# A change to a kernel

A Trainium2 kernel in raw Bass. Each change is traced through the code before it is run; then its result is given, and at the end why.

## The inputs

From the reference program:

~~~python
kernel_name = 'mk_lm_tower_d1_tok_ids2048_r4_fe0bb3'
~~~

The reference program's inputs, by name, type and shape:

~~~text
x: int32 [2, 1024]
L0_tok_hot_token_ids: int32 [8000]
L0_tok_hot_emb_w: float32 [8000, 512]
L0_tok_cold_emb_w: float32 [24000, 128]
L0_tok_proj_w: float32 [512, 128]
L0_attn_w_project: float32 [1536, 512]
L0_attn_w_out: float32 [512, 512]
L0_ffn_Wr: float32 [16, 512]
L0_ffn_bias: float32 [16]
L0_ffn_Wg: float32 [16, 512, 256]
L0_ffn_Wu: float32 [16, 512, 256]
L0_ffn_Wd: float32 [16, 256, 512]
L0_ffn_sWg: float32 [512, 256]
L0_ffn_sWu: float32 [512, 256]
L0_ffn_sWd: float32 [256, 512]
~~~

## The kernel

This version passes the check below. Parts that the changes do not touch are left out, as marked.

~~~python
from contextlib import ExitStack
import concourse.bass as bass
from concourse import mybir
F32 = mybir.dt.float32
F32R = mybir.dt.float32r
BF16 = mybir.dt.bfloat16
I32 = mybir.dt.int32
U32 = mybir.dt.uint32
ALU = mybir.AluOpType
ACT = mybir.ActivationFunctionType
AX = mybir.AxisListType
P = 128
VOCAB, NUM_HOT, NUM_COLD = 32000, 8000, 24000
BATCH, SEQ, D = 2, 1024, 512
T = BATCH * SEQ
NT = T // P
KC = D // P
LATENT = 128
HEADS, HD = 16, 32
GROUPS, GH = HEADS // 4, 4
ATT_SCALE = float(HD) ** -0.5
QT = SEQ // P
LN_EPS = 1e-5
E, TOPK, FF = 16, 2, 256
W_EPS = 1e-9
HI = VOCAB // 256
HOT_P, HOT_C = 125, 64
SKIP = 100000.0
TILES = TOPK * T // P + E - 1
WRING = 4
LAG = 4
SPLIT0 = 5
SLOT_RING = 6
# ... lines 34 to 40 stand in the diff
        self.eng, self.sem, self.n = eng, sem, start
    def __call__(self, ins):
        ins.then_inc(self.sem, 1)
        self.n = self.n + 1
        self.eng.wait_ge(self.sem, self.n)
def build(nc, a, out):
    ctx = ExitStack()
    with ctx:
        def sb(name, shape, dt=F32, where=ctx):
            return where.enter_context(nc.sbuf_tensor(name, shape, dt))
        def sem(name):
            return ctx.enter_context(nc.semaphore(name))
        ident = sb("ident", [P, P])
        ident_bf = sb("ident_bf", [P, P], BF16)
        tri_bf = sb("tri_bf", [P, P], BF16)
        ones_bf = sb("ones_bf", [P, P], BF16)
        mask_bf = sb("mask_bf", [P, P], BF16)
        iota_bf = sb("iota_bf", [P, 256], BF16)
        half_neg = sb("half_neg", [P, 1])
        iota_e = sb("iota_e", [P, E])
        iota_p128 = sb("iota_p128", [P, T // P])
        iota_j = sb("iota_j", [P, TILES])
        iota_f = sb("iota_f", [P, P])
        tok_no1 = sb("tok_no1", [P, NT])
        upto_e = sb("upto_e", [P, E, E])
        psum = ctx.enter_context(nc.psum_tensor("psum", [P, 8, 512], F32))
        def bank(i, n=1):
            return psum[:, i:i + n, :].rearrange("p a n -> p (a n)")
        xn2_dram = nc.dram_tensor("xn2_scratch", [T, D], F32, kind="Internal").ap()
        h_dram = nc.dram_tensor("h_scratch", [T, D], F32, kind="Internal").ap()
        xnT = sb("xnT", [P, KC, T])
# ... lines 72 to 106 left out
        projT = tk("projT", [LATENT, D])
        hot_all = tk("hot_all", [P, NT, D])
# ... lines 109 to 112 left out
        stats = tk("stats", [P, 2, 6])
        mv = tk("mv", [P, 2, 2])
        rstd = tk("rstd", [P, 2])
        xn = tk("xn", [P, 2, D])
        tok_ctx.close()
        attnT = sb("attnT", [P, GROUPS * T])
        att_ctx = ExitStack()
        ak = lambda name, shape, dt=F32: sb(name, shape, dt, att_ctx)
        w_unit = ak("w_unit", [P, KC, 3 * P])
        full = ak("full", [P, 2, 512])
        part_hi = ak("part_hi", [P, 2, SEQ], F32R)
        part_lo = ak("part_lo", [P, 2, SEQ], F32R)
        q_stack, k_stack, v_unit = [], [], []
        for b in range(BATCH):
            v_unit.append(ak(f"v_unit{b}", [P, QT, P]))
            q_stack.append(ak(f"q_stack{b}", [P, GH, SEQ], F32R))
            k_stack.append(ak(f"k_stack{b}", [P, GH, SEQ], F32R))
        nmax = ak("nmax", [P, 4])
        probs = [ak(f"probs{i}", [P, SEQ]) for i in range(PSLOTS)]
        probsT = [ak("probsT0", [P, GH, SEQ - P]), ak("probsT1", [P, GH, SEQ])]
        z_sum = ak("z_sum", [P, 2, GH])
        z_rec = ak("z_rec", [P, 2, GH])
        z_inv = ak("z_inv", [P, 2, GH, HD])
        z_rows = ak("z_rows", [P, 2, P])
        att_ctx.close()
        acc = sb("acc", [P, NT, D])
        op_ctx = ExitStack()
        wo_hi = sb("wo_hi", [P, KC, D], F32R, op_ctx)
        wo_lo = sb("wo_lo", [P, KC, D], F32R, op_ctx)
        at_hi = sb("at_hi", [P, 2, D], F32R, op_ctx)
# ... lines 143 to 154 stand in the diff
        wr = sb("wr", [P, KC, E])
        bias = sb("bias", [P, E])
        xn2 = sb("xn2", [P, 2, D])
        stats2 = sb("stats2", [P, 2, 6])
        mv2 = sb("mv2", [P, 2, 2])
        rstd2 = sb("rstd2", [P, 2])
        ws_hi = sb("ws_hi", [P, KC + 2, D], F32R)
        ws_lo = sb("ws_lo", [P, KC + 2, D], F32R)
        w_dn = sb("w_dn", [P, WRING, 2, D])
        ws_full = w_dn[:, :, :, :].rearrange("p s k n -> p (s k) n")
        xs_hi = sb("xs_hi", [P, 2, D], F32R)
        xs_lo = sb("xs_lo", [P, 2, D], F32R)
        gs_hi = sb("gs_hi", [P, 2, FF], F32R)
        gs_lo = sb("gs_lo", [P, 2, FF], F32R)
        logits = sb("logits", [P, NT, E])
        row_red = sb("row_red", [P, NT])
        probs_e = sb("probs_e", [P, NT, E])
        top_v = sb("top_v", [P, NT, 8])
        top_i = sb("top_i", [P, NT, 8], U32)
        top_f = sb("top_f", [P, NT, TOPK])
        w_sum = sb("w_sum", [P, NT])
        w_top = sb("w_top", [P, NT, TOPK])
        oh_e = sb("oh_e", [P, TOPK, NT, E])
        oh_any = sb("oh_any", [P, NT, E], BF16)
        count_e = sb("count_e", [P, E])
        tiles_e = sb("tiles_e", [P, E])
        tiles_to = sb("tiles_to", [P, E])
        tiles_to_i = sb("tiles_to_i", [P, E], I32)
        base_e = sb("base_e", [P, E])
        pos_all = sb("pos_all", [P, NT, E])
        pos_pick = sb("pos_pick", [P, NT, E])
# ... lines 186 to 189 left out
        tile_e = sb("tile_e", [P, TILES])
        tile_e_i = sb("tile_e_i", [P, TILES], I32)
        slot_hi = sb("slot_hi", [P, SLOT_RING, 2, TILES])
        slot_f = sb("slot_f", [P, TILES])
        slot_tok = sb("slot_tok", [P, TILES], I32)
        slot_w = sb("slot_w", [P, TILES])
        slot_pad = sb("slot_pad", [P, TILES])
        slot_out = sb("slot_out", [P, TILES], I32)
# ... lines 198 to 205 left out
        s_athi = sem("attention_tile_high_ready")
        s_atlo = sem("attention_tile_low_ready")
        s_rtw = sem("router_weights_loaded")
        s_hl = [sem(f"h_loaded{i}") for i in range(NT)]
        s_sw = sem("shared_weights_loaded")
        s_wshi = sem("shared_weights_high_ready")
        s_wslo = sem("shared_weights_low_ready")
        s_xshi = sem("shared_rows_high_ready")
        s_xslo = sem("shared_rows_low_ready")
        s_gshi = sem("shared_gated_high_ready")
        s_op = sem("output_projected")
        s_acc = sem("residual_ready")
        s_var2 = sem("variance2_ready")
        s_rstd2 = sem("rstd2_ready")
        s_xn2 = sem("xn2_ready")
        s_xst = [sem(f"xn2_stored{i}") for i in range(2)]
        s_x2T = sem("xn2_turned")
        s_x2C = sem("xn2T_ready")
        s_lg = sem("logits_summed")
        s_lgc = sem("logits_copied")
        s_shift = sem("logits_shifted")
        s_exp = sem("router_exp_ready")
        s_oh = sem("choices_ready")
        s_rank = sem("ranks_summed")
        s_slot = sem("slot_onehots_ready")
        s_slotm = sem("slot_matmuls_done")
        s_plan = sem("plan_ready")
        s_gu = sem("gate_up_ready")
        s_silu = sem("silu_ready")
        s_gated = sem("gated_ready")
        s_gT = sem("gated_turned")
# ... lines 237 to 243 stand in the diff
        s_wr = sem("expert_weights_ready")
        s_yadd = sem("y_added")
        s_pad = sem("spare_rows_stored")
        s_out = sem("out_stored")
        s_w = sem("unit_weights_loaded")
        s_fill = sem("projection_ready")
        s_fact = sem("projection_copied_by_act")
        s_fdve = sem("projection_copied_by_dve")
        s_hi = sem("high_parts_ready")
        s_lo = sem("low_parts_ready")
        s_stack = [sem(f"stacks_loaded{b}") for b in range(BATCH)]
        s_S = sem("scores_ready")
        s_M = sem("row_max_ready")
        s_E = sem("probs_ready")
        s_T = sem("probs_turned")
        s_Ca = sem("probsT_copied_by_act")
        s_Cd = sem("probsT_copied_by_dve")
        s_Zr = sem("z_reciprocal_ready")
        s_Z = sem("z_inverse_ready")
        s_PV = sem("heads_summed")
        s_ZR = sem("z_rows_ready")
        s_AT = sem("attnT_ready")
        s_in = sem("ids_loaded")
        s_proj = sem("projT_loaded")
        s_const = sem("constants_ready")
        s_pool = sem("pool_step")
        s_dve = sem("dve_step")
        s_act = sem("act_step")
        s_ohhi = sem("hot_onehot_hi_ready")
        s_ohlo = sem("hot_onehot_lo_ready")
        s_row = sem("hot_row_part_ready")
        s_chunk = sem("even_chunk_part_ready")
        s_chunk_act = sem("odd_chunk_part_ready")
        s_table = sem("table_summed")
        s_seen = sem("seen_counted")
        s_zero = sem("gather_buffers_zeroed")
        s_zeros = sem("zero_row_ready")
        s_base = sem("base_summed")
        s_tab = sem("tables_ready")
        s_toh = sem("token_onehot_ready")
        s_tohT = sem("token_onehot_turned")
        s_tohC = sem("token_onehot_copied")
# ... lines 286 to 292 stand in the diff
        s_cvec = sem("cold_projected")
        s_h = sem("h_ready")
        s_hst = sem("h_stored")
        s_var = sem("variance_ready")
        s_rstd = sem("rstd_ready")
        s_xn = sem("xn_ready")
        s_xT = sem("xn_turned")
        s_xC = sem("xnT_ready")
        block = ctx.enter_context(nc.Block())
        BATCHES = 4
        PER = NT // BATCHES
        HEAD = 16
        STACKED = 16 * 8 * GH
        STEPS = QT * GH
        FILLS = 6
        def turned_banks(i):
            return 1 if i < 4 else 2
        def copier(i, h, k):
            return "dve" if k else "act"
        banks = [(i, h, k) for i in range(QT) for h in range(GH) for k in range(turned_banks(i))]
        UB = len(banks)
        UCOPY = {e: sum(copier(*x) == e for x in banks) for e in ("act", "dve")}
        def bank_no(i, h, k):
            return banks.index((i, h, k))
        def copies(e, upto):
            return sum(copier(*x) == e for x in banks[:upto])
        def wait_bank_free(pe, u, n):
            m = n - 2
            x = banks[m % UB]
            v = u if m >= 0 else u - 1
            e = copier(*x)
            pe.wait_ge(s_Ca if e == "act" else s_Cd, HEAD + v * UCOPY[e] + copies(e, m % UB + 1))
        def load_w(sp, g):
            sp.dma_start(w_unit[:, :, :], a["wqkv"][g] if isinstance(g, int) else
                         a["wqkv"][bass.ds(g, 1), :, :, :].rearrange("o p k n -> (o p) k n")).then_inc(s_w, 16)
        def stack(sp, u, b, sides=(0, 1), first=False):
            if not first:
                sp.wait_ge(s_S, HEAD + (u - 1) * STEPS)
            for side in sides:
                st = (q_stack, k_stack)[side][b]
                sp.wait_ge(s_lo, HEAD + 4 * u + 2 * side + 2)
                for r in range(4):
                    low = r % 2 if side == 0 else r // 2
                    src = part_lo if low else part_hi
                    for h in range(GH):
                        sp.dma_start(st[32 * r:32 * r + 32, h, :].bitcast(F32),
                                     src[32 * h:32 * h + 32, side, :].bitcast(F32)).then_inc(s_stack[b], 16)
        def att_sp(sp):
# ... lines 341 to 346 left out
            with sp.Fori(0, GROUPS - 1) as g:
# ... lines 348 to 351 left out
        def split_part(pool, u, b, side, half, loaded):
            c = slice(half * 512, half * 512 + 512)
            pool.wait_ge(s_fact if side == 0 else s_fdve, HEAD + 3 * u + half + 1)
            if loaded is not None:
                pool.wait_ge(s_stack[1 - b], loaded)
            passed(pool)
            pool.tensor_copy(part_hi[:, side, c], full[:, side, :]).then_inc(s_hi, 1)
            pool.wait_ge(s_hi, HEAD + 4 * u + 2 * side + half + 1)
            pool.tensor_tensor(part_lo[:, side, c], full[:, side, :],
                               part_hi[:, side, c].bitcast(F32), ALU.subtract).then_inc(s_lo, 1)
        def att_pool(pool):
            def split(u, b, loaded):
                for side in range(2):
                    for half in range(2):
                        split_part(pool, u, b, side, half, loaded)
# ... lines 367 to 370 left out
            with pool.Fori(0, GROUPS - 1) as g:
                group(g, False)
            group(GROUPS - 1, True)
        def fill_evac(eng, who, u, f, b):
            src = bank(7)
            n = HEAD + FILLS * u + f + 1
            if f in (0, 1) and who == "act":
                eng.wait_ge(s_fill, n)
                eng.wait_ge(s_lo, HEAD + 4 * u + (f if f else -2))
                eng.activation(full[:, 0, :], src, ACT.Copy, scale=-ATT_SCALE).then_inc(s_fact, 1)
# ... lines 381 to 392 left out
        def fill_piece(pe, u, b, f, k, loads):
# ... lines 394 to 397 left out
            if f < 4:
                side, half = f // 2, f % 2
                t0 = b * SEQ + half * 512
                mm = pe.matmul(bank(7), w_unit[:, k, side * P:(side + 1) * P], xnT[:, k, t0:t0 + 512],
                               start=(k == 0), stop=(k == KC - 1), skip_group_check=True)
            else:
                t0 = b * SEQ + ((f - 4) * 4 + k) * P
                for c in range(KC):
                    mm = pe.matmul(bank(7)[:, k * P:(k + 1) * P], xnT[:, c, t0:t0 + P],
                                   w_unit[:, c, 2 * P:3 * P], start=(c == 0), stop=(c == KC - 1))
            if k == KC - 1:
                mm.then_inc(s_fill, 1)
        def att_pe(pe):
            def scores(u, b, n):
# ... lines 412 to 415 left out
                for c0 in range(0, (i + 1) * P, 512):
                    c1 = min(max((i + 1) * P, c0 + 256), c0 + 512)
                    own = c0 <= i * P < c1
                    mm = pe.matmul(dst[:, c0:c1], qs, k_stack[b][:, h, c0:c1], start=True, stop=not own)
                    if own:
                        mm = pe.matmul(dst[:, i * P:(i + 1) * P], ident_bf[:, :], mask_bf[:, :], start=False,
                                       stop=True)
                mm.then_inc(s_S, 1)
            def turn(u, n):
                i, h = n // GH, n % GH
                pe.wait_ge(s_E, HEAD + u * STEPS + n + 1)
                for k in range(turned_banks(i)):
                    m = bank_no(i, h, k)
                    wait_bank_free(pe, u, m)
                    for j in range(4 * k, min(4 * k + 4, i + 1)):
                        mm = pe.transpose(bank(4 + m % 2)[:, (j - 4 * k) * P:(j - 4 * k + 1) * P],
                                          probs[n % PSLOTS][:, j * P:(j + 1) * P], ident[:, :])
                    mm.then_inc(s_T, 1)
            def heads(u, b, i):
# ... lines 435 to 443 left out
                pe.transpose(bank(6)[:, P:2 * P], z_inv[:, i % 2, :, :].rearrange("p h d -> p (h d)"),
                             ident[:, :]).then_inc(s_PV, 1)
# ... lines 446 to 469 left out
            with pe.Fori(0, GROUPS - 1) as g:
# ... lines 471 to 490 left out
        def att_act(act):
            def exp(u, n):
# ... lines 493 to 500 left out
                act.activation(probs[n % PSLOTS][:, 0:(i + 1) * P], bank(2 * (n % 2), 2)[:, 0:(i + 1) * P], ACT.Exp,
                               bias=nmax[:, n % 4:n % 4 + 1], scale=-1.0,
# ... lines 503 to 522 left out
            with act.Fori(0, GROUPS - 1) as g:
# ... lines 524 to 530 left out
        def att_dve(dve):
# ... lines 532 to 544 left out
            def normalize(u, b, i, g):
                dve.wait_ge(s_ZR, HEAD + u * QT + i + 1)
                dst = attnT[:, bass.ds(g * T + (b * SEQ + i * P), P)]
                dve.tensor_tensor(dst, bank(6)[:, 0:P], z_rows[:, i % 2, :], ALU.mult).then_inc(s_AT, 1)
            def unit(u, b, g, pg, nxt):
                for n in range(STEPS):
# ... lines 551 to 555 left out
                    elif pg is not None:
                        copy_turned(dve, "dve", u - 1, STEPS + n - 2)
                    if n % GH == 0:
                        if n:
                            z_invert(u, n // GH - 1)
                        elif pg is not None:
                            z_invert(u - 1, QT - 1)
                    if n % GH == 3:
                        if n > GH:
                            normalize(u, b, n // GH - 1, g)
                        elif pg is not None:
                            normalize(u - 1, 1 - b, QT - 1, pg)
            unit(0, 0, 0, None, True)
            with dve.Fori(0, GROUPS - 1) as g:
# ... lines 570 to 584 left out
        LAST = TILES - 1
        SHARED = NT
# ... lines 587 to 589 left out
        def moe_sp(sp):
# ... lines 591 to 608 left out
            for c in range(NT):
                sp.wait_ge(s_xn2, c + 1)
                sp.dma_start(xn2_dram[c * P:(c + 1) * P, :], xn2[:, c % 2, :]).then_inc(s_xst[c % 2], 16)
            def load(e, s):
                src_gu = a["wgu"][bass.ds(e, 1), :, :, :].rearrange("o p k n -> (o p) k n")
                src_dn = a["wd"][bass.ds(e, 1), :, :, :].rearrange("o p k n -> (o p) k n")
# ... lines 615 to 630 left out
            sp.dma_start(out[T:T + P, :], acc[:, 0, :]).then_inc(s_pad, 16)
            sp.wait_ge(s_plan, PLANNED)
            with sp.Fori(1, E // WRING) as m:
                for s in range(WRING):
                    done = sp.value_load(tiles_to_i[0:1, bass.ds(WRING * m + (s - WRING), 1)], min_val=0,
                                         max_val=TILES)
                    sp.wait_ge(s_y, done + SHARED)
                    load(WRING * m + s, s)
                    ready(m, s)
            sp.wait_ge(s_yadd, 16 * TILES)
        def moe_pool(pool):
# ... lines 642 to 647 left out
            def split_weights(c):
                w = (KC + 2) * D // NT
                part = lambda x: x.rearrange("p k n -> p (k n)")[:, c * w:(c + 1) * w]
                if c == 0:
                    pool.wait_ge(s_sw, 32)
                pool.tensor_copy(part(ws_hi[:, :, :]), part(ws_full[:, 0:KC + 2, :])).then_inc(s_wshi, 1)
                pool.wait_ge(s_wshi, c + 1)
                pool.tensor_tensor(part(ws_lo[:, :, :]), part(ws_full[:, 0:KC + 2, :]),
                                   part(ws_hi[:, :, :]).bitcast(F32), ALU.subtract).then_inc(s_wslo, 1)
            def split_rows(c):
                s = c % 2
                src = xnT[:, :, c * P:(c + 1) * P]
                pool.wait_ge(s_x2C, c + 1)
                if c >= 2:
                    pool.wait_ge(s_gu, c - 1)
                hi = xs_hi[:, s, :].rearrange("p (k n) -> p k n", k=KC)
                lo = xs_lo[:, s, :].rearrange("p (k n) -> p k n", k=KC)
                pool.tensor_copy(hi, src).then_inc(s_xshi, 1)
                pool.wait_ge(s_xshi, c + 1)
                pool.tensor_tensor(lo, src, hi.bitcast(F32), ALU.subtract).then_inc(s_xslo, 1)
            for c in range(NT):
                pool.wait_ge(s_var2, c + 1)
                if c >= 2:
                    pool.wait_ge(s_xn2, c - 1)
                pool.tensor_tensor(rstd2[:, c % 2:c % 2 + 1], mv2[:, c % 2, 1:2], half_neg[:, :],
                                   ALU.pow).then_inc(s_rstd2, 1)
                if 0 <= c - SPLIT0 < NT // 2:
                    split_weights(2 * (c - SPLIT0))
                    split_weights(2 * (c - SPLIT0) + 1)
                if c in (NT - 3, NT - 2):
                    split_rows(c - NT + 3)
            for c in range(2, NT):
# ... lines 680 to 694 stand in the diff
                pool.wait_ge(s_yc, j + 1)
                if j >= 1:
                    pool.wait_ge(s_yadd, 16 * j)
# ... lines 698 to 704 stand in the diff
            pool.wait_ge(s_out, 16 * NT)
            pool.wait_ge(s_pad, 16)
            passed(pool)
            for j in range(TILES):
                add(j)
                if j + GATHER_AHEAD < TILES:
                    gather(j + GATHER_AHEAD)
        def moe_act(act):
            def router_exp(q):
                r = slice(q * (NT // 2), (q + 1) * (NT // 2))
                act.wait_ge(s_shift, q + 1)
                act.activation(probs_e[:, r, :], logits[:, r, :], ACT.Exp).then_inc(s_exp, 1)
            def attention_high(c):
                if c >= 2:
                    act.wait_ge(s_op, c - 1)
                act.copy(at_hi[:, c % 2, :].rearrange("p (g n) -> p g n", g=GROUPS),
                         attn_tile(c)).then_inc(s_athi, 1)
            act.wait_ge(s_AT, ATT_DONE)
            for c in range(4):
                attention_high(c)
            for c in range(NT):
                act.wait_ge(s_x2T, c + 1)
                act.copy(xnT[:, :, c * P:(c + 1) * P],
                         bank(2 + c % 2).rearrange("p (k n) -> p k n", k=KC)).then_inc(s_x2C, 1)
                if c + 4 < NT:
                    attention_high(c + 4)
                if c == NT // 2 + 2:
                    router_exp(0)
            router_exp(1)
            def silu(n, p):
                act.wait_ge(s_gu, n + 1)
                if not isinstance(n, int) or n >= 2:
                    act.wait_ge(s_gated, n - 1)
                act.activation(silu_g[:, p, :], bank(2 + p)[:, 0:FF], ACT.Silu).then_inc(s_silu, 1)
            def turn_copy(n, p):
                act.wait_ge(s_gT, n + 1)
                if not isinstance(n, int) or n >= 2:
                    act.wait_ge(s_y, n - 1)
                act.copy(gated_T[:, p, :], bank(4 + p)[:, 0:FF]).then_inc(s_gC, 1)
            def turn_high(n):
                act.wait_ge(s_gT, n + 1)
                if n >= 2:
                    act.wait_ge(s_y, n - 1)
                act.copy(gs_hi[:, n % 2, :], bank(4 + n % 2)[:, 0:FF]).then_inc(s_gshi, 1)
            for n in range(SHARED):
# ... lines 750 to 781 stand in the diff
                s = c % 2
                dve.wait_ge(s_op, c + 1)
                dve.wait_ge(s_hl[c], 16)
                step(dve.tensor_tensor(acc[:, c, :], acc[:, c, :], bank(s), ALU.add))
                step(dve.bn_stats(stats2[:, s, :], acc[:, c, :]))
                step(dve.bn_aggr(mv2[:, s, :], stats2[:, s, :]))
                dve.tensor_scalar(mv2[:, s, 1:2], mv2[:, s, 1:2], LN_EPS, None, ALU.add).then_inc(s_var2, 1)
            def norm2(c):
                s = c % 2
                dve.wait_ge(s_rstd2, c + 1)
                if c >= 2:
                    dve.wait_ge(s_x2T, c - 1)
                    dve.wait_ge(s_xst[s], 16 * (c // 2))
                dve.tensor_scalar(xn2[:, s, :], acc[:, c, :], mv2[:, s, 0:1], rstd2[:, s:s + 1],
                                  ALU.subtract, ALU.mult).then_inc(s_xn2, 1)
            def logit(c):
                dve.wait_ge(s_lg, c + 1)
                if c == 0:
                    dve.wait_ge(s_rtw, 32)
                dve.tensor_tensor(logits[:, c, :], bank(4 + c % 2)[:, 0:E], bias[:, :], ALU.add).then_inc(s_lgc, 1)
            def over_e(x, tiles=NT):
                return x.unsqueeze(2).to_broadcast([P, tiles, E])
            def half_tiles(q):
                return slice(q * (NT // 2), (q + 1) * (NT // 2))
            def router_shift(q):
                r = half_tiles(q)
                dve.wait_ge(s_lgc, (q + 1) * (NT // 2))
                step(dve.tensor_reduce(row_red[:, r], logits[:, r, :], AX.X, ALU.max))
                dve.tensor_tensor(logits[:, r, :], logits[:, r, :], over_e(row_red[:, r], NT // 2),
                                  ALU.subtract).then_inc(s_shift, 1)
# ... lines 812 to 845 left out
            def weights():
# ... lines 847 to 852 left out
                for k in range(TOPK):
                    step(dve.tensor_tensor(oh_e[:, k, :, :], iota_e[:, :].unsqueeze(1).to_broadcast([P, NT, E]),
                                           over_e(top_f[:, :, k]), ALU.is_equal))
                dve.tensor_tensor(oh_any[:, :, :], oh_e[:, 0, :, :], oh_e[:, 1, :, :], ALU.add).then_inc(s_oh, 1)
            def places():
                dve.wait_ge(s_rank, 1)
                step(dve.tensor_copy(count_e[:, :], bank(0)[:, NT * E:NT * E + E]))
                ee = [P, E, E]
# ... lines 861 to 870 left out
            def choice_places():
                rank = bank(0)[:, 0:NT * E].rearrange("p (c e) -> p c e", e=E)
                step(dve.tensor_tensor(pos_all[:, :, :], rank, base_e[:, :].unsqueeze(1).to_broadcast([P, NT, E]),
# ... lines 874 to 881 left out
            def tile_experts():
                je = [P, TILES, E]
# ... lines 884 to 886 left out
                dve.tensor_scalar(tile_e_i[:, :], tile_e[:, :], float(E - 1), None, ALU.min).then_inc(s_plan, 1)
# ... lines 888 to 898 left out
            def slot_tokens():
                dve.wait_ge(s_slotm, TOPK * NT)
                dve.tensor_copy(slot_w[:, :], bank(1)[:, TILES:2 * TILES]).then_inc(s_plan, 1)
                step(dve.tensor_scalar(slot_f[:, :], bank(1)[:, 0:TILES], -1.0, None, ALU.add))
                dve.tensor_scalar(slot_tok[:, :], slot_f[:, :], 0.0, None, ALU.max).then_inc(s_plan, 1)
                step(dve.tensor_scalar(pad_row[:, :], tok_no1[:, 0:1], float(T), None, ALU.add))
                step(dve.tensor_scalar(slot_pad[:, :], slot_f[:, :], 0.0, pad_row[:, :], ALU.is_lt, ALU.mult))
                dve.tensor_tensor(slot_out[:, :], slot_pad[:, :], slot_f[:, :], ALU.add).then_inc(s_plan, 1)
            def gate(n, p):
                dve.wait_ge(s_silu, n + 1)
                if not isinstance(n, int) or n >= 2:
# ... lines 910 to 912 left out
            def turn_low(n):
                dve.wait_ge(s_gshi, n + 1)
                dve.tensor_tensor(gs_lo[:, n % 2, :], bank(4 + n % 2)[:, 0:FF], gs_hi[:, n % 2, :].bitcast(F32),
                                  ALU.subtract).then_inc(s_gC, 1)
            def shared_add(c):
                dve.wait_ge(s_y, c + 1)
# ... lines 919 to 921 left out
            for n in range(SHARED):
# ... lines 923 to 944 left out
            def row_copy(m, s, first):
                dve.wait_ge(s_xT2, 2 * m + (s + 1))
                if not first:
                    dve.wait_ge(s_gu, SHARED + 2 * m + (s - 1))
                dve.tensor_copy(x_T[:, s, :], bank(s)).then_inc(s_xC2, 1)
            shared_add(SHARED - 2)
            row_copy(0, 0, True)
            turn_low(SHARED - 1)
            row_copy(0, 1, True)
            shared_add(SHARED - 1)
            gate(SHARED, 0)
            with dve.Fori(1, TILES // 2) as m:
                row_copy(m, 0, False)
                gate(SHARED + 2 * m - 1, 1)
                row_copy(m, 1, False)
                gate(SHARED + 2 * m, 0)
            row_copy(TILES // 2, 0, False)
            gate(SHARED + LAST - 1, 1)
            gate(SHARED + LAST, 0)
        def moe_pe(pe):
            def shared_gate_up(n, k0, k1):
                p = n % 2
                if k0 == 0:
                    pe.wait_ge(s_xslo, n + 1)
                    if n >= 2:
                        pe.wait_ge(s_gated, n - 1)
                for k in range(k0, k1):
                    for t, (x, w) in enumerate(((xs_hi, ws_hi), (xs_lo, ws_hi), (xs_hi, ws_lo))):
                        mm = pe.matmul(bank(2 + p), x[:, p, k * P:(k + 1) * P], w[:, k, :],
                                       start=(k == 0 and t == 0), stop=(k == KC - 1 and t == 2),
                                       skip_group_check=True)
                if k1 == KC:
                    mm.then_inc(s_gu, 1)
            pe.wait_ge(s_AT, ATT_DONE)
            pe.wait_ge(s_wolo, KC)
            for c in range(NT + 3):
                if c < NT:
# ... lines 982 to 984 left out
                    for g in range(GROUPS):
                        for t, (x, w) in enumerate(((at_hi, wo_hi), (at_lo, wo_hi), (at_hi, wo_lo))):
                            mm = pe.matmul(bank(c % 2), x[:, c % 2, g * P:(g + 1) * P], w[:, g, :],
                                           start=(g == 0 and t == 0), stop=(g == GROUPS - 1 and t == 2))
                    mm.then_inc(s_op, 1)
                if 2 <= c <= NT + 1:
# ... lines 991 to 994 left out
                    for k in range(KC):
                        mm = pe.transpose(bank(2 + t % 2)[:, k * P:(k + 1) * P], xn2[:, t % 2, k * P:(k + 1) * P],
                                          ident[:, :])
                    mm.then_inc(s_x2T, 1)
# ... lines 999 to 1002 left out
                if c >= 3:
# ... lines 1004 to 1009 left out
                    for k in range(KC):
                        mm = pe.matmul(bank(4 + t % 2)[:, 0:E], xnT[:, k, t * P:(t + 1) * P], wr[:, k, :],
                                       start=(k == 0), stop=(k == KC - 1))
                    mm.then_inc(s_lg, 1)
            def ranks():
# ... lines 1015 to 1017 left out
                pe.matmul(b[:, 0:NT * E], tri_bf[:, :], flat, start=True, stop=False, skip_group_check=True)
                for c in range(NT):
                    if c < NT - 1:
                        pe.matmul(b[:, (c + 1) * E:NT * E].rearrange("p (c e) -> p c e", e=E), ones_bf[:, :],
                                  oh_any[:, c, :].unsqueeze(1).to_broadcast([P, NT - 1 - c, E]),
                                  start=False, stop=False, skip_group_check=True)
                    mm = pe.matmul(b[:, NT * E:NT * E + E], ones_bf[:, :], oh_any[:, c, :], start=False,
                                   stop=(c == NT - 1), skip_group_check=True)
                mm.then_inc(s_rank, 1)
            def slots(n0, n1):
                for n in range(n0, n1):
                    pe.wait_ge(s_slot, 3 * n + 3)
                    pe.matmul(bank(1)[:, 0:2 * TILES], slot_lo[:, n % SLOT_RING, :],
                              slot_hi[:, n % SLOT_RING, :, :].rearrange("p a n -> p (a n)"), start=(n == 0),
                              stop=(n == TOPK * NT - 1), skip_group_check=True).then_inc(s_slotm, 1)
            def gate_up(n, p, k0, k1, lhs, rhs):
                if k0 == 0 and (not isinstance(n, int) or n >= 2):
                    pe.wait_ge(s_gated, n - 1)
                for k in range(k0, k1):
                    mm = pe.matmul(bank(2 + p), lhs(k), rhs(k), start=(k == 0), stop=(k == KC - 1),
                                   skip_group_check=True)
                if k1 == KC:
                    mm.then_inc(s_gu, 1)
            def turn_gated(n, p):
                pe.wait_ge(s_gated, n + 1)
                if not isinstance(n, int) or n >= 2:
                    pe.wait_ge(s_gC, n - 1)
                for k in range(2):
                    mm = pe.transpose(bank(4 + p)[:, k * P:(k + 1) * P], gated[:, p, k * P:(k + 1) * P], ident[:, :])
                mm.then_inc(s_gT, 1)
            def shared_down(n):
                p = n % 2
                pe.wait_ge(s_gC, n + 1)
                if n >= 2:
                    pe.wait_ge(s_acc, n - 1)
                for k in range(2):
                    for t, (g, w) in enumerate(((gs_hi, ws_hi), (gs_lo, ws_hi), (gs_hi, ws_lo))):
                        mm = pe.matmul(bank(6 + p), g[:, p, k * P:(k + 1) * P], w[:, KC + k, :],
                                       start=(k == 0 and t == 0), stop=(k == 1 and t == 2))
                mm.then_inc(s_y, 1)
            for n in range(SHARED):
                if n:
                    shared_gate_up(n, 0, 2)
                    turn_gated(n - 1, (n - 1) % 2)
                    shared_gate_up(n, 2, KC)
                if n >= 1:
                    shared_down(n - 1)
                if n == 3:
# ... lines 1066 to 1102 stand in the diff
                for k in range(2):
                    mm = pe.matmul(bank(6 + p), gated_T[:, p, k * P:(k + 1) * P],
                                   w_dn[:, bass.ds(half, 1), k, :].rearrange("p o n -> p (o n)"), start=(k == 0),
# ... lines 1106 to 1122 stand in the diff
            sp.dma_start(tok_ids[:, :], a["tok_ids"]).then_inc(s_in, 16)
            sp.dma_start(projT[:, :], a["projT"]).then_inc(s_proj, 16)
            sp.wait_ge(s_zeros, 1)
            per = NT // ZERO_PARTS
            for k in range(ZERO_PARTS):
                sp.dma_start(hot_all[:, k * per:(k + 1) * per, :],
                             xn[:, 0, :].unsqueeze(1).to_broadcast([P, per, D])).then_inc(s_zero, 16)
            sp.dma_start(cold_all[:, :, :],
                         xn[:, 0, 0:LATENT].unsqueeze(1).to_broadcast([P, NT, LATENT])).then_inc(s_zero, 16)
            sp.wait_ge(s_table, 1)
            load_w(sp, 0)
            for c in range(NT):
                sp.wait_ge(s_h, c + 1)
                sp.dma_start(h_dram[c * P:(c + 1) * P, :], hot_vec[c][:, :]).then_inc(s_hst, 16)
                if c == NT - LAG:
                    stack(sp, 0, 0, (0,), first=True)
            stack(sp, 0, 0, (1,), first=True)
            att_sp(sp)
            moe_sp(sp)
        @block.gpsimd
        def _(pool):
            for s in (s_lo, s_hi):
                pool.sem_inc(s, HEAD)
            pool.memset(xn[:, 0, :], 0.0).then_inc(s_zeros, 1)
            for m, v in ((ident, 0.0), (ident_bf, 0.0), (tri_bf, 1.0), (mask_bf, 0.0)):
                pool.memset(m[:, :], v).then_inc(s_pool, 1)
            pool.memset(ones_bf[:, :], 1.0).then_inc(s_const, 1)
            pool.memset(half_neg[:, :], -0.5).then_inc(s_const, 1)
            pool.iota(iota_bf[:, :], pattern=[[1, 256]], base=0, channel_multiplier=0,
                      allow_small_or_imprecise_dtypes=True).then_inc(s_const, 1)
# ... lines 1153 to 1156 left out
            for m, pattern, base, rows in (
                    (iota_e, [[1, E]], 0, 0), (iota_p128, [[P, T // P]], 0, 0), (iota_j, [[1, TILES]], 0, 0),
# ... lines 1159 to 1163 left out
            pool.affine_select(out=upto_e[:, :, :], in_=upto_e[:, :, :], compare_op=ALU.is_ge, fill=0.0, base=0,
                               pattern=[[1, E], [-1, E]], channel_multiplier=0).then_inc(s_moec, 1)
            pool.wait_ge(s_pool, 4)
            for m in (ident, ident_bf):
# ... lines 1168 to 1174 left out
            for c in range(NT):
                pool.wait_ge(s_rows, c // PER + 1)
                pool.indirect_dma_start(
                    out=cold_lat[c][:, :], out_offset=None, in_=a["cold_emb"],
                    in_offset=bass.IndirectOffsetOnAxis(ap=cold_row[:, c:c + 1], axis=0),
                    bounds_check=NUM_COLD - 1, oob_is_err=False).then_inc(s_coldg[c], 16)
                pool.indirect_dma_start(
                    out=hot_vec[c][:, :], out_offset=None, in_=a["hot_emb"],
                    in_offset=bass.IndirectOffsetOnAxis(ap=hot_row[:, c:c + 1], axis=0),
                    bounds_check=NUM_HOT - 1, oob_is_err=False).then_inc(s_hotg[c], 16)
                if c >= LAG + 1:
                    inv_std(pool, c - LAG - 1)
            for c in range(NT - LAG - 1, NT):
                inv_std(pool, c)
                if c < NT - 1:
                    half = c - NT + LAG + 1
                    split_part(pool, 0, 0, half // 2, half % 2, None)
# ... lines 1192 to 1194 left out
        def _(act):
# ... lines 1196 to 1198 left out
            for c in range(HOT_C):
                act.wait_ge(s_ohhi, c + 1)
                act.activation(oh_hi_row[:, c, :], oh_hi[:, c, :], ACT.Copy, scale=row64[:, :]).then_inc(s_row, 1)
                if c % 2:
                    act.wait_ge(s_ohlo, c + 1)
                    act.activation(oh_lo[:, c, 1, :], oh_lo[:, c, 0, :], ACT.Copy,
                                   scale=chunk1[:, c:c + 1]).then_inc(s_chunk_act, 1)
# ... lines 1206 to 1209 left out
            for c in range(NT + 3):
# ... lines 1211 to 1215 left out
                if c >= 3:
                    t = c - 3
                    act.wait_ge(s_xT, t + 1)
                    act.copy(xnT[:, :, t * P:(t + 1) * P],
# ... lines 1220 to 1225 left out
        def _(dve):
# ... lines 1227 to 1292 left out
            def embed(c):
                s = c % 2
                dve.wait_ge(s_cvec, c + 1)
                dve.wait_ge(s_hotg[c], 16)
# ... lines 1297 to 1323 left out
        def _(pe):
# ... lines 1325 to 1327 left out
            for c in range(HOT_C):
# ... lines 1329 to 1333 left out
                mm = pe.matmul(bank(0)[0:HI, 256:512], oh_hi_row[:, c, :], oh_lo[:, c, 0, :],
                               start=False, stop=(c == HOT_C - 1), skip_group_check=True)
            mm.then_inc(s_table, 1)
            for k in range(2):
                pe.wait_ge(s_toh, 8 * k + 8)
                for c in range(8):
                    mm = pe.transpose(bank(2 + k).bitcast(BF16)[0:HI, c * P:(c + 1) * P], tok_oh[:, 8 * k + c, :],
                                      ident_bf[:, :])
                mm.then_inc(s_tohT, 1)
# ... lines 1343 to 1357 left out
            for c in range(NT + 3):
                if c < NT:
# ... lines 1360 to 1362 left out
                    pe.transpose(bank(6 if c % 2 else 0)[:, 0:P], cold_lat[c][:, :],
                                 ident[:, :]).then_inc(s_coldT, 1)
# ... lines 1365 to 1373 left out
                if c >= 3:
# ... lines 1375 to 1378 left out
                    for k in range(KC):
                        mm = pe.transpose(bank(2 + t % 2)[:, k * P:(k + 1) * P], xn[:, t % 2, k * P:(k + 1) * P],
                                          ident[:, :])
                    mm.then_inc(s_xT, 1)
# ... lines 1383 to 1389 left out
def layouts(f):
    import numpy as np
    c = np.ascontiguousarray
    def gate_up(wg, wu):
        return c(np.concatenate([wg, wu], -1).reshape(-1, KC, P, D).transpose(0, 2, 1, 3))
    def down(wd):
        return c(wd.reshape(-1, FF // P, P, D).transpose(0, 2, 1, 3))
    return {
        "tok_ids": c(f["x"].reshape(NT, P).T),
# ... lines 1399 to 1401 left out
        "projT": c(f["L0_tok_proj_w"].T),
        "wqkv": c(f["L0_attn_w_project"].reshape(3, GROUPS, P, KC, P).transpose(1, 4, 3, 0, 2)
                  .reshape(GROUPS, P, KC, 3 * P)),
        "woT": c(f["L0_attn_w_out"].T.reshape(KC, P, D).transpose(1, 0, 2)),
        "wrT": c(f["L0_ffn_Wr"].T.reshape(KC, P, E).transpose(1, 0, 2)),
        "bias": c(np.broadcast_to(f["L0_ffn_bias"], (P, E))),
# ... lines 1408 to 1412 left out
def kernel(**inputs):
# ... lines 1414 to 1421 left out
    out = nc.dram_tensor("out_0", (T + P, D), F32, kind="ExternalOutput").ap()
    build(nc, aps, out)
    r = run_bass_kernel_spmd(nc, [arrays], core_ids=[0])
    return r.results[0]["out_0"][:T].reshape(BATCH, SEQ, D)
~~~

## The check

Each version is built for the chip and then run in the instruction-level simulator with its race detector on. The run must end, and the outputs must be finite and agree with the reference within bounds. A version can fail by a data race, a semaphore race, a deadlock, NaN or inf, wrong values, a read of memory that it has not written, or a refusal by the build. The simulator fills memory that was never written with NaN and refuses most reads of bytes that still belong to an earlier tile.

## Change 1, to the kernel above

~~~diff
--- before.py
+++ after.py
@@ -34,7 +34,8 @@
 SLOT0 = 6
 FILL0 = NT // BATCH + 3
 PSLOTS = 2
-GATHER_AHEAD = 4
+ROUTED_RING = 8
+GATHER_AHEAD = 6
 ZERO_PARTS = 4
 class Chain:
     def __init__(self, eng, sem, start=0):
@@ -143,12 +144,14 @@
         at_lo = sb("at_lo", [P, 2, D], F32R, op_ctx)
         op_ctx.close()
         wo = acc[:, NT - KC:NT, :]
-        x_rows = [sb(f"x_rows{i}", [P, D]) for i in range(2)]
+        half_cols = lambda i, side: xnT[:, i // 2, side * SEQ + (i % 2) * D:side * SEQ + (i % 2) * D + D]
+        x_rows = [half_cols(i, 0) for i in range(ROUTED_RING)]
+        y_rows = [half_cols(i, 1) for i in range(ROUTED_RING)]
+        sb("output_projection_room", [P, 4 * D])
         x_T = sb("x_T", [P, 2, D])
         silu_g = sb("silu_g", [P, 2, FF])
         gated = sb("gated", [P, 2, FF])
         gated_T = sb("gated_T", [P, 2, FF])
-        y_sb = sb("y_sb", [P, 2, D])
         slot_lo = sb("slot_lo", [P, SLOT_RING, P])
         cmp_j = sb("cmp_j", [P, TILES, E])
         cmp_e = sb("cmp_e", [P, E, E])
@@ -237,7 +240,6 @@
         s_gC = sem("gated_T_ready")
         s_y = sem("down_ready")
         s_yc = sem("y_copied")
-        s_xg = [sem(f"rows_gathered{i}") for i in range(2)]
         s_xT2 = sem("rows_turned")
         s_xC2 = sem("rows_T_ready")
         s_wl = [sem(f"expert_loaded{i}") for i in range(WRING)]
@@ -286,7 +288,8 @@
         s_look = sem("lookup_multiplied")
         s_looked = sem("lookup_reduced")
         s_rows = sem("row_numbers_ready")
-        s_hotg = [sem(f"hot_gathered{i}") for i in range(NT)]
+        s_xg = [sem(f"rows_gathered{i}") for i in range(ROUTED_RING)]
+        s_hotg = s_xg + [sem(f"hot_gathered{i}") for i in range(ROUTED_RING, NT)]
         s_coldg = [sem(f"cold_gathered{i}") for i in range(NT)]
         s_coldT = sem("cold_turned")
         s_coldC = sem("cold_copied")
@@ -680,15 +683,16 @@
                 split_rows(c)
             for s in range(2):
                 pool.wait_ge(s_xst[s], 16 * (NT // 2))
+            pool.wait_ge(s_xslo, NT)
             pool.wait_ge(s_plan, PLANNED)
             def gather(j):
-                s = j % 2
-                if j >= 2:
-                    pool.wait_ge(s_xT2, j - 1)
-                    pool.wait_ge(s_xg[s], 16 * (j // 2))
+                s = j % ROUTED_RING
+                if j >= ROUTED_RING:
+                    pool.wait_ge(s_xT2, j - ROUTED_RING + 1)
+                    pool.wait_ge(s_xg[s], 16 * (j // ROUTED_RING + 1))
                     passed(pool)
                 pool.indirect_dma_start(
-                    out=x_rows[s][:, :], out_offset=None, in_=xn2_dram,
+                    out=x_rows[s], out_offset=None, in_=xn2_dram,
                     in_offset=bass.IndirectOffsetOnAxis(ap=slot_tok[:, j:j + 1], axis=0),
                     bounds_check=T - 1, oob_is_err=False).then_inc(s_xg[s], 16)
             def add(j):
@@ -698,7 +702,7 @@
                 passed(pool)
                 pool.indirect_dma_start(
                     out=out, out_offset=bass.IndirectOffsetOnAxis(ap=slot_out[:, j:j + 1], axis=0),
-                    in_=y_sb[:, j % 2, :], in_offset=None, bounds_check=T + P - 1, oob_is_err=True,
+                    in_=y_rows[j % ROUTED_RING], in_offset=None, bounds_check=T + P - 1, oob_is_err=True,
                     compute_op=ALU.add).then_inc(s_yadd, 16)
             for j in range(GATHER_AHEAD):
                 gather(j)
@@ -750,32 +754,23 @@
                 if n >= 1:
                     turn_high(n - 1)
                 silu(n, n % 2)
-            def routed(m, s, first, added):
-                n = SHARED + 2 * m + s
-                q = 1 - s
-                if first:
-                    turn_high(n - 1)
+            def y_scale(j):
+                act.wait_ge(s_y, SHARED + j + 1)
+                if j >= ROUTED_RING:
+                    act.wait_ge(s_yadd, 16 * (j - ROUTED_RING + 1))
+                act.activation(y_rows[j % ROUTED_RING], bank(6 + j % 2), ACT.Copy,
+                               scale=slot_w[:, j:j + 1]).then_inc(s_yc, 1)
+            for j in range(TILES):
+                if j == 0:
+                    turn_high(SHARED - 1)
+                    act.wait_ge(s_xslo, NT)
                 else:
-                    turn_copy(n - 1, q)
-                silu(n, s)
-                if not first:
-                    y_scale(n - 1, q, added)
-            def y_scale(n, q, added):
-                act.wait_ge(s_y, n + 1)
-                if added is not None:
-                    act.wait_ge(s_yadd, added)
-                act.activation(y_sb[:, q, :], bank(6 + q), ACT.Copy,
-                               scale=slot_w[:, bass.ds(n - SHARED, 1)]).then_inc(s_yc, 1)
-            routed(0, 0, True, None)
-            routed(0, 1, False, None)
-            routed(1, 0, False, None)
-            routed(1, 1, False, 16)
-            with act.Fori(2, TILES // 2) as m:
-                routed(m, 0, False, 16 * (2 * m - 2))
-                routed(m, 1, False, 16 * (2 * m - 1))
-            routed(TILES // 2, 0, False, 16 * (LAST - 2))
+                    turn_copy(SHARED + j - 1, (j - 1) % 2)
+                silu(SHARED + j, j % 2)
+                if j >= 1:
+                    y_scale(j - 1)
             turn_copy(SHARED + LAST, 0)
-            y_scale(SHARED + LAST, 0, 16 * (LAST - 1))
+            y_scale(LAST)
         def moe_dve(dve):
             step = Chain(dve, s_dve2)
             def residual(c):
@@ -1066,37 +1061,39 @@
                     ranks()
                 if SLOT0 < n <= SLOT0 + 7:
                     slots(5 * (n - SLOT0 - 1), min(5 * (n - SLOT0 - 1) + 5, TOPK * NT))
-            def turn_rows(m, s, first):
-                pe.wait_ge(s_xg[s], 16 * (m + 1))
-                if not first:
-                    pe.wait_ge(s_xC2, 2 * m + (s - 1))
+            def turn_rows(j):
+                pe.wait_ge(s_xg[j % ROUTED_RING], 16 * (j // ROUTED_RING + 2))
+                if j >= 2:
+                    pe.wait_ge(s_xC2, j - 1)
                 for k in range(KC):
-                    mm = pe.transpose(bank(s)[:, k * P:(k + 1) * P], x_rows[s][:, k * P:(k + 1) * P], ident[:, :])
+                    mm = pe.transpose(bank(j % 2)[:, k * P:(k + 1) * P],
+                                      x_rows[j % ROUTED_RING][:, k * P:(k + 1) * P], ident[:, :])
                 mm.then_inc(s_xT2, 1)
-            def routed(m, s, before, after):
-                n = SHARED + 2 * m + s
-                e = pe.value_load(tile_e_i[0:1, bass.ds(2 * m + s, 1)], min_val=0, max_val=E - 1)
+            def routed(j):
+                n, s = SHARED + j, j % 2
+                e = pe.value_load(tile_e_i[0:1, j:j + 1], min_val=0, max_val=E - 1)
                 half = pe.snap(e % WRING)
-                half_before = expert_half(2 * m + (s - 1)) if before else None
+                half_before = expert_half(j - 1) if j else None
                 pe.wait_ge(s_wr, e + 1)
-                pe.wait_ge(s_xC2, 2 * m + (s + 1))
+                pe.wait_ge(s_xC2, j + 1)
                 lhs = lambda k: x_T[:, s, k * P:(k + 1) * P]
                 rhs = lambda k: w_gu[:, bass.ds(half, 1), k, :].rearrange("p o n -> p (o n)")
                 gate_up(n, s, 0, 2, lhs, rhs)
                 turn_gated(n - 1, 1 - s)
                 gate_up(n, s, 2, KC, lhs, rhs)
-                if after is not None:
-                    turn_rows(*after)
-                if before:
-                    down_of(n - 1, 1 - s, 2 * m + (s - 1), half_before)
+                if j < LAST:
+                    turn_rows(j + 1)
+                if j:
+                    down_of(j - 1, half_before)
                 else:
                     shared_down(SHARED - 1)
             def expert_half(j):
-                e = pe.value_load(tile_e_i[0:1, bass.ds(j, 1)], min_val=0, max_val=E - 1)
+                e = pe.value_load(tile_e_i[0:1, j:j + 1], min_val=0, max_val=E - 1)
                 return pe.snap(e % WRING)
-            def down_of(n, p, j, half):
-                pe.wait_ge(s_gC, n + 1)
-                if isinstance(j, int) and j < 2:
+            def down_of(j, half):
+                p = j % 2
+                pe.wait_ge(s_gC, SHARED + j + 1)
+                if j < 2:
                     pe.wait_ge(s_acc, SHARED + j - 1)
                 else:
                     pe.wait_ge(s_yc, j - 1)
@@ -1106,17 +1103,11 @@
                                    stop=(k == 1))
                 mm.then_inc(s_y, 1)
             pe.wait_ge(s_plan, PLANNED)
-            turn_rows(0, 0, True)
-            routed(0, 0, False, (0, 1, True))
-            routed(0, 1, True, (1, 0, False))
-            routed(1, 0, True, (1, 1, False))
-            with pe.Fori(2, TILES // 2) as m:
-                routed(m - 1, 1, True, (m, 0, False))
-                routed(m, 0, True, (m, 1, False))
-            routed(TILES // 2 - 1, 1, True, (TILES // 2, 0, False))
-            routed(TILES // 2, 0, True, None)
+            turn_rows(0)
+            for j in range(TILES):
+                routed(j)
             turn_gated(SHARED + LAST, 0)
-            down_of(SHARED + LAST, 0, LAST, expert_half(LAST))
+            down_of(LAST, expert_half(LAST))
         @block.sync
         def _(sp):
             sp.dma_start(hot_ids[:, :], a["hot_ids"]).then_inc(s_in, 16)
~~~

### Trace

1. The hunks in order.
   - Constants: `ROUTED_RING = 8`, and `GATHER_AHEAD` goes from 4 to 6.
   - Buffers: two `x_rows` tensors and `y_sb` go. `half_cols` places eight gather slots and eight result slots inside `xnT`, and `output_projection_room` of `4 * D` floats is added.
   - Semaphores: two old `s_xg` go. Eight new ones are also the first eight of `s_hotg`.
   - Pool: a wait on `s_xslo`, a ring of 8 in `gather`, and `add` reads `y_rows`.
   - ACT: the `routed` loop is unrolled, and `y_scale` uses the ring.
   - PE: `turn_rows`, `routed` and `down_of` take a plain `j`, with 47 unrolled trips.

2. Slot geometry. TILES = 2*2048/128 + 15 = 47 and LAST = 46. `xnT` is `[P, 4, 2048]` F32. Slot i takes plane `i // 2`, columns `side*1024 + (i%2)*512`, width 512. Slot 0 x is plane 0, 0..511; slot 7 x is plane 3, 512..1023; slot 7 y is plane 3, 1536..2047. All 16 pieces are disjoint and within bounds. Each is an F32 `[P, 512]` pattern with partitions in dim 0, which is legal for DMA, transpose input and ACT output.

3. Who still reads `xnT` when gather 0 writes it? There are three printed users in this phase.
   - ACT copies of turned xn2 write it. Pool waits `s_x2C, c + 1` for every tile in `split_rows`.
   - Pool's `split_rows` reads it. The eight Q7 cores are not held together by program order, and a DMA is another agent, so a completion wait is needed: `pool.wait_ge(s_xslo, NT)`. The count is 2 calls in the first loop plus 14 in `range(2, NT)` = 16 = NT. The hi copy is covered by `s_xshi, c + 1` before each lo.
   - PE router matmuls read `xnT[:, k, t*P...]`. Each ends in `s_lg`, DVE's `logit` waits on it, and choices, ranks and plan follow, so `pool.wait_ge(s_plan, PLANNED)` comes later.

4. ACT writes the upper halves. `y_scale(0)` follows `act.wait_ge(s_xslo, NT)` and waits `s_y >= 17`. PE issues its router matmuls long before the matmul for that count, and matmuls complete in program order. Could the `s_xslo` wait hang? The last split, c = 15, needs `s_gu >= 14`, from shared tile 13, whose ACT work (`silu`, `turn_high`) precedes this point. No cycle.

5. Semaphore values on shared `s_xg`. The hot gather leaves 16. Routed gather j adds one more.
   - j = 0: no wait by Pool; the counter goes to 32, and PE waits `16*(0+2)` = 32.
   - j = 8: Pool waits `s_xT2 >= 1` and `s_xg[0] >= 32`; PE waits 48.
   - j = 46: slot 6, `j // 8` = 5; Pool waits `s_xT2 >= 39` and 96; PE waits 112 = 16 + 6*16.
   Could a routed increment meet the embedding's `dve.wait_ge(s_hotg[c], 16)`? DVE passes that in the embedding, far before it increments `s_plan`, which Pool awaits. Only one DMA per slot is in flight, since Pool waits for the full previous count, so partial counts do not mix. The list is built before the block bodies run, and the total falls by 2.

6. Gathers 6 and 7 have no slot wait. They are first uses of slots 6 and 7, after `s_xslo` and `s_plan` on the same queue. For j >= 8, `s_xT2 >= j - 7` means `turn_rows(j - 8)` has completed, the last reader of that slot.

7. Result ring. `y_scale(8)` waits `s_yadd >= 16`, so add 0 has read slot 0. `y_scale(46)` waits 16*39 = 624, adds 0..38, and slot 6 was last used by add 38. `add(j)` waits `s_yc, j + 1` and `s_yadd, 16 * j`, so the accumulating DMAs stay serial and no count on `s_yadd` is ambiguous.

8. PSUM. `turn_rows(j)` writes bank `j % 2` after `s_xC2 >= j - 1`, meaning row copy j - 2 has left it; for j = 0 and 1, ranks and slots in banks 0 and 1 were read by DVE. Is that before `s_plan` is full? The last plan step depends on `slot_f`, read from bank 1, and bank 0 ranks feed the positions from which slots come. `down_of(0)` writes bank 6 after `s_acc >= 15`, `down_of(1)` writes bank 7 after 16, and `down_of(2)` writes bank 6 after `s_yc >= 1`. `y_scale(j)` reads bank `6 + j % 2`; SHARED = 16 is even, so the parities match the old ones.

9. ACT order. Old: turn_high(15), silu(16), turn_copy(16), silu(17), y_scale of tile 0. The new loop gives the same at j = 0 and 1. A middle trip, j = 20: turn_copy(35, 1), silu(36, 0), y_scale(19). The end: turn_copy(62, 0), y_scale(46). `silu` and `turn_copy` keep their waits for integer n. DVE's rolled loop counts to the same absolute values.

10. PE order. j = 0: gate_up(16), turn_gated(15, 1), turn_rows(1), shared_down(15). j = 46: turn_rows is skipped, down_of(45) runs; then turn_gated(62, 0), down_of(46). That is 47 row turns, 47 `s_y` after the shared ones, and 47 `s_yc`. The removed `s_xC2` and `s_xg` waits all have counterparts.

11. Progress. Pool issues gathers 0..5 before waiting on `s_out`, which needs shared tile 15's add. That needs rows 0 and 1, both already gathered. `gather(j + 6)` wants `s_xT2 >= j - 1`, already implied by `add(j)`. No cycle.

12. Space and aliasing. Removed: 4096 + 4096 bytes; added: 8192. The room, `x_T`, `silu_g`, `gated` and `gated_T` end at 18432 from the start of the op region, exactly where `y_sb` ended, so `slot_lo` and everything after keep their addresses. `x_T` moves from `wo_hi` to `wo_lo` (8192..12288), `silu_g` and `gated` to 12288..16384 in `wo_lo`, and `gated_T` into `at_hi`. First writes: `silu(0)` after `s_gu`, behind all output projection matmuls on PE; `gate` after `s_silu`; `x_T` after `s_xT2`; `gated_T` in the routed phase. All come after the last read of the old contents.

13. Register use. `pe.value_load` and `pe.snap` now appear about 95 times each in straight line, against roughly 15 before. Live values are few: e, half, half_before. Whether the builder reuses registers rests on a builder class not printed; the Trainium skill does not say. This remains a residual risk of refusal.

14. Weighing. No printed line shows a fault. The riskiest new access is the gather into `xnT` columns still being split and used by the router; it is closed by `pool.wait_ge(s_xslo, NT)` together with the `s_plan` wait. The next is the shared `s_xg` count, closed by the `+ 2` on PE. The forecast is a pass, with register pressure in the unrolled PE code as the main doubt.

Verdict before the run: it passes the check (chance of passing: 84 in 100).

### Result

The version passed the check. It also gave the right result on a Trainium2 chip.

## Why change 1 passed

A near version failed with a data race:

~~~text
RaceCondition: Single-core race (core 0)
WRITE(at_hi) without proper synchronization with prior op WRITE(wr) that updates router_weights_loaded to 16, but this WRITE only waited on router_weights_loaded >= 0. The prior op is SDMA packets on HWDGE queue of SP (qSPDynamicHW) engines 0,1,2,3,4,5,6,7,8,9,10,11,12,13,14,15 (#301 on engine 0).
Prior Instruction I-304 :  SP DMACopy out=[dt.float32@wr_set:[[64, 128], [1, 64]]] in=[dt.float32@in_wrT_set:[[64, 128], [1, 64]]] queue=qSPDynamicHW mode=Copy oob_is_err=True cce_op=AluOpType.bypass single_packet=False ant_dge_precooked=True  update:S[router_weights_loaded]+=16
[cut]
~~~

From that version to this one:

~~~diff
--- before.py
+++ after.py
@@ -148,4 +148,5 @@
         x_rows = [half_cols(i, 0) for i in range(ROUTED_RING)]
         y_rows = [half_cols(i, 1) for i in range(ROUTED_RING)]
+        sb("output_projection_room", [P, 4 * D])
         x_T = sb("x_T", [P, 2, D])
         silu_g = sb("silu_g", [P, 2, FF])
~~~

The fragile place is the silent reuse of the closed op region, whose layout the change alters. That region is 24576 bytes: `wo_hi` and `wo_lo` take 8192 each, `at_hi` is 16384..20480 and `at_lo` ends it. The change drops `x_rows` (4096) and `y_sb` (4096) and adds `sb("output_projection_room", [P, 4 * D])` (8192). So `gated_T` ends at 18432, where `y_sb` ended; `slot_lo` ends at 21504, `cmp_j` at 24512, `cmp_e` at 25536, and `wr` begins there, past the region.

Without the room, `wr` (256 bytes) begins at 17344, inside the even half of `at_hi`. SP loads it by DMA, and the write of `at_hi`, likely the `act.copy` in `attention_high`, waits on `s_AT` and, from tile 2, on `s_op`, but not on `s_rtw`, the semaphore of that load. The message says of that semaphore that the write "only waited on router_weights_loaded >= 0".

The deciding rule, that a write to bytes which another tensor's DMA has written needs proper synchronization with that DMA, comes from the message. The room restores the disjoint addresses that the old buffers gave in the passing kernel.

The new use of `xnT` holds through `pool.wait_ge(s_xslo, NT)` and the wait for `s_plan`; PE's `16 * (j // ROUTED_RING + 2)` allows for the 16 left by the hot gathers.

The trace in hindsight. The forecast was right. Step 12 decided the layout: its sum, 18432 on both sides, shows that `slot_lo` and all after it keep their addresses. The near version, where they move down by 8192 bytes, fails on one of them, `wr`. It did not name `wr` or carry the sum on to 25536, and step 14 ranked the `xnT` gather as riskiest instead. The order of the router and rank reads before `s_plan` in steps 3 and 8 rested partly on left-out lines. Step 13's doubt about registers, with 94 `pe.value_load` calls against 14 before, is settled: the build accepted them. The chip run was also right.

To carry over. When a change removes or adds buffers allocated after a closed scope, add up the new addresses through every later tensor that is loaded early, and check that none moves into bytes the old scope's users still read or write.
